# A change to a kernel

A Trainium2 kernel in raw Bass. Each change is traced through the code before it is run; then its result is given, and at the end why.

## The inputs

From the reference program:

~~~python
kernel_name = 'mk_gnn_resnorm_d1_gnn_r8_da2d11'
~~~

The reference program's inputs, by name, type and shape:

~~~text
x: float32 [6250, 128]
src: int32 [100000]
dst: int32 [100000]
L0_gnn_W_msg_1: float32 [128, 128]
L0_gnn_b_msg_1: float32 [128]
L0_gnn_W_msg_2: float32 [128, 128]
L0_gnn_b_msg_2: float32 [128]
L0_gnn_W_msg_3: float32 [128, 128]
L0_gnn_b_msg_3: float32 [128]
L0_gnn_W_att_1: float32 [256, 1]
L0_gnn_b_att_1: float32 [1]
L0_gnn_W_att_2: float32 [256, 1]
L0_gnn_b_att_2: float32 [1]
L0_gnn_W_att_3: float32 [256, 1]
L0_gnn_b_att_3: float32 [1]
L0_gnn_W_c1: float32 [256, 128]
L0_gnn_b_c1: float32 [128]
L0_gnn_W_c2: float32 [128, 128]
L0_gnn_b_c2: float32 [128]
~~~

## The kernel

This version passes the check below. Parts that the changes do not touch are left out, as marked.

~~~python
import itertools
import math
import numpy as np
import concourse.bass as bass
import concourse.mybir as mybir
from contextlib import ExitStack
P = 128
HEADS = 3
WIN = 48
TILES = 2
GROUP = TILES * P
ROW = P + HEADS
CHUNK = 4
COLS = CHUNK * P
UNIT = 8
DONE = float(1 << 20)
# ... lines 17 to 20 left out
SUMS_AT = 64
FLT_MAX = 3.4028234663852886e38
EPS = 1e-5
DOWN = 2.0 ** 64
REACH = 40.0
HOT = 4
# ... lines 27 to 32 left out
TWO, THREE = 2, 3
# ... lines 34 to 56 left out
def gnn_program(nc, x, x_t, src, dst, w_first, w_rest, b_rows, table, hot_table, near_table, q_table, early_table, ok_table, out,
# ... lines 58 to 88 left out
        return sum(len(items_of(h)) for h in range(g))
# ... lines 90 to 122 left out
    with ctx:
# ... lines 124 to 131 left out
        x_cols = logits_or_x[:, 0:TWO * COLS].rearrange("p (j n) -> p j n", j=TWO)
        cap = sb("cap", [P, n_rows])
        acc = sb("acc", [P, HEADS + 1, n_pad])
        sums_all = acc[SUMS_AT:SUMS_AT + HEADS + 1, HEADS, :]
# ... lines 136 to 147 left out
        w3, wc2 = rest_w[:, 0:P], rest_w[:, 3 * P:4 * P]
        wc1 = rest_w[:, P:3 * P].rearrange("p (h f) -> p h f", h=2)
        w_logit = rest_w[:, 4 * P:4 * P + 2 * HEADS]
        bc1 = rest_w[:, 4 * P + 2 * HEADS:4 * P + 2 * HEADS + 1]
        row_b = sb("row_b", [P, 2 * P + 2 * HEADS])
        b3_all, bc2_all, b_logit = row_b[:, 0:P], row_b[:, P:2 * P], row_b[:, 2 * P:2 * P + 2 * HEADS]
        ident = sb("ident", [P, P])
# ... lines 155 to 184 left out
        v_fin = fin[:, 4 * COLS:5 * COLS].rearrange("p (i f) -> p i f", f=P)
        hidden = fin[:, 5 * COLS:6 * COLS]
# ... lines 187 to 189 left out
        node_sums = sb("node_sums", [P, 2, CHUNK, HEADS + 1])
        scale = sb("scale", [P, 2, CHUNK, HEADS])
# ... lines 192 to 260 left out
        bank = [ctx.enter_context(nc.psum_tensor(f"bank{i}", [P, 512], f32)) for i in range(8)]
        h1, at = area(0, 2, COLS)
        h2, at = area(at, 2, COLS)
        rows, at = area(at, THREE, CHUNK, ROW)
        T_RING = 5
        x_ring, at = area(at, T_RING, COLS)
        part_rest, at = area(at, n_blocks, HEADS)
# ... lines 268 to 287 left out
        s_wu = sem("s_wu")
# ... lines 289 to 351 left out
        with Straight(nc) as block:
            @block.sync
            def _(sp):
# ... lines 355 to 359 left out
                def store_rows(c):
# ... lines 361 to 365 left out
                    else:
                        to, of = table[c * COLS:n_nodes, :], rows[0:n, c % THREE, 0, :]
# ... lines 368 to 393 left out
            def _(act):
# ... lines 395 to 400 left out
                for s in range(n_chunks + 3):
                    if s < n_chunks:
# ... lines 403 to 410 left out
                        act.activation(h1[:, c % 2, 0:n], bank[L1_BANKS[c % 2]][:, 0:n], ACT.Relu,
                                       bias=b1[:, 0:1]).then_inc(s_h1, 1)
                    if 0 <= s - 3 < n_chunks:
                        d = s - 3
                        nb, m = blocks_of(d), min(nodes_of(d), P)
# ... lines 416 to 421 left out
            def _(dve):
# ... lines 423 to 444 left out
                for g in range(0, n_hot, CELL):
                    of = slice(g, min(g + CELL, n_hot)), slice(0, 1)
                    dve.memset(wide[of], float(width_of(g)))
                    last = dve.memset(cap[of], float(hot_nodes - width_of(g)))
# ... lines 449 to 456 left out
                for s in range(n_chunks + 2):
# ... lines 458 to 472 left out
                    if 0 <= s - 1 < n_chunks:
                        d = s - 1
                        nb, m = blocks_of(d), min(nodes_of(d), P)
# ... lines 476 to 517 left out
            def _(pe):
# ... lines 519 to 522 left out
                for s in range(n_chunks + 2):
# ... lines 524 to 541 left out
                    if 0 <= s - 2 < n_chunks:
# ... lines 543 to 549 left out
                        for i in range(blocks_of(c)):
# ... lines 551 to 553 left out
                            last = pe.matmul(bank[LOGIT_BANK + c % 2][0:m, i * 6:(i + 1) * 6],
# ... lines 555 to 557 left out
        gath, at = area(0, RING * CHUNK, ROW)
        short_most = max(len(u) * TILES * width_of(g) for u in again_order for g in u)
        n_wt = HEADS * max(THREE * short_most, TWO * columns_most)
        wt, at = area(at, 1, n_wt)
        mask, at = area(at, THREE, columns_most)
        logit, at = area(at, TWO, UNIT * HEADS)
        expo, at = area(at, TWO, UNIT * HEADS)
        a_col, at = area(at, THREE, UNIT, HEADS + 1)
        most = max(HOT_WIDTHS)
        start_hot, at = area(at, (hot_nodes + most) // 2)
        start_hot = start_hot.bitcast(bf16)
        tally_rows, at = area(at, most * (HEADS + 1) // 2)
# ... lines 570 to 574 left out
        hot_block, at = area(at, BLOCKS, 1 + ROW)
        assert at <= WORK
        Q_BANKS, SUM_BANKS, EXP_BANK, SIDE_BANKS = (1, 3), (0, 2), 4, (5, 6, 7)
        HOT_BANKS = SIDE_BANKS + (EXP_BANK,)
# ... lines 579 to 604 left out
        finals = [(sum(sizes[:c]), nb) for c, nb in enumerate(sizes)]
        FINAL_EVERY, FINAL_STEPS = (3, 3), 8
        LAST, LAST_FROM = len(finals) - 1, 2
        A, B, C = LAST - 3, LAST - 2, LAST - 1
# ... lines 609 to 613 left out
        U = len(first_order)
        final_at = []
# ... lines 616 to 620 left out
        ready = [at - 2 for at in final_at[:A]] + [expected_end(A), expected_end(B), expected_end(C), U - 1]
        final_tail = {
# ... lines 623 to 632 left out
        def line(c):
            return 2 if c == LAST else c % 2
        def user(c, n):
            return c - n if c < LAST else c - 2 * n
        def of(sems, c):
            return sems[int(c == LAST)]
        def rank(c):
            return c if c < LAST else 0
        def ahead(c):
            return range(c) if c < LAST else range(0)
        def least_node(i):
            return max([0] + [sum(finals[c]) * P for c in range(len(finals)) if ready[c] < i])
        node_limits = [0] * n_groups
        for i, u in enumerate(first_order):
# ... lines 647 to 650 left out
        assert n_groups <= (THREE - 1) * columns_most
# ... lines 652 to 703 left out
        s_ha = sem("s_ha")
        s_sum = sem("s_sum")
        s_acc = sem("s_acc")
# ... lines 707 to 709 left out
        s_xg = [sem(f"s_xg{j}") for j in range(3)]
        s_ft = [sem(f"s_ft{j}") for j in range(TWO)]
        s_fs = [sem(f"s_fs{j}") for j in range(TWO)]
        s_fu = [sem(f"s_fu{j}") for j in range(TWO)]
        s_fk = [sem(f"s_fk{j}") for j in range(TWO)]
        s_fv = [sem(f"s_fv{j}") for j in range(TWO)]
        s_fr = [sem(f"s_fr{j}") for j in range(TWO)]
        s_fh = [sem(f"s_fh{j}") for j in range(TWO)]
        s_f2 = [sem(f"s_f2{j}") for j in range(TWO)]
        s_fx = sem("s_fx")
        s_fy = [sem(f"s_fy{j}") for j in range(TWO)]
        s_fd = [sem(f"s_fd{j}") for j in range(TWO)]
        s_fi = [sem(f"s_fi{j}") for j in range(TWO)]
        s_fn = [sem(f"s_fn{j}") for j in range(TWO)]
        s_fo = [sem(f"s_fo{j}") for j in range(3)]
        s_last = sem("s_last")
        def final_banks(c):
# ... lines 727 to 733 stand in the diff
        ADDED = HEADS - 1
        def scaled_to(c, half):
            return sum(ADDED * finals[d][1] for d in ahead(c)) + ADDED * sum(len(b) for b in halves(c)[:half + 1])
        def all_scaled(c):
            return scaled_to(c, len(halves(c)) - 1)
        def rows_of_final(c, ring, of):
            b, nb = finals[c]
            at = first_slot(c)
            whole = min(nb, n_nodes // P - b)
# ... lines 743 to 746 left out
            if whole < nb:
# ... lines 748 to 750 left out
        x_late = shared[:, 0:sum(nb for _, nb in finals[B:]) * P].rearrange("p (i f) -> p i f", f=P)
        late_at = [sum(finals[d][1] for d in range(B, c)) for c in range(B, LAST + 1)]
        n_late = sum(finals[c][1] for c in range(B, LAST + 1))
        assert n_late * P <= TWO * HEADS * (P + 1)
        def x_of(c):
            nb = finals[c][1]
            if c >= B:
                return x_late[:, late_at[c - B]:late_at[c - B] + nb, :]
            return x_fin[:, c % 2, first_slot(c):first_slot(c) + nb, :]
        def late_bias(dve):
            dve.wait_ge(s_wu, 32)
            dve.wait_ge(s_xl, 32)
            here = x_late[:, 0:n_late, :]
            dve.tensor_tensor(here, here, bc2_all[:, :].unsqueeze(1).to_broadcast([P, n_late, P]),
# ... lines 765 to 782 stand in the diff
                                        sums_all[:, (b + i) * P:(b + i + 1) * P],
                                        ident[SUMS_AT:SUMS_AT + 4, SUMS_AT:SUMS_AT + 4])
                last.then_inc(of(s_ft, c), 1)
            elif step in (1, 2) and step <= len(halves(c)):
                half = step - 1
                if half >= 1:
                    pe.wait_ge(of(s_fv, c), scaled_to(c, half - 1))
                elif c < LAST:
                    pe.wait_ge(of(s_fs, c), 3 * c + 1)
                for i in halves(c)[half]:
                    to = bank[(FIRST_BANK, SECOND_BANK)[i % 2]]
                    nodes = slice((b + i) * P, (b + i + 1) * P)
                    for k in range(HEADS):
                        last = pe.matmul(to[:, k * P:(k + 1) * P], acc[:, k, nodes], wc1[:, 1, :],
                                         start=True, stop=True)
                last.then_inc(of(s_fu, c), 1)
            elif step == 3:
                if 1 <= c < LAST:
                    pe.wait_ge(of(s_fy, c), FINAL_Y * (c - 1) + 1)
                pe.wait_ge(s_xg[line(c)], 16 * (c // 2 + 1 if c < LAST else 1))
                pe.matmul(bank[THIRD_BANK][:, 0:nb * P], wc1[:, 0, :], x_cols[:, c % 2, at * P:(at + nb) * P],
                          start=True, stop=False)
                pe.wait_ge(of(s_fv, c), all_scaled(c))
                for i in range(nb):
                    last = pe.matmul(bank[THIRD_BANK][:, i * P:(i + 1) * P], v_fin[:, at + i, :], ident[:, :],
                                     start=False, stop=i == nb - 1)
                last.then_inc(of(s_fr, c), 1)
            elif step == 4:
                pe.wait_ge(of(s_fh, c), rank(c) + 1)
                for i in range(nb):
                    last = pe.matmul(bank[THIRD_BANK][:, i * P:(i + 1) * P],
# ... lines 814 to 820 stand in the diff
            if step in (2, 3) and step - 1 <= len(halves(c)):
                half = step - 2
                act.wait_ge(of(s_fu, c), halves_to(c, half))
                if half == 0:
                    act.wait_ge(of(s_fs, c), 3 * (rank(c) + 1))
                    if c >= 1:
                        act.wait_ge(s_fr[0], user(c, 1) + 1)
                for i in halves(c)[half]:
                    act.activation(v_fin[:, at + i, :], bank[(FIRST_BANK, SECOND_BANK)[i % 2]][:, 0:P], ACT.Copy,
                                   scale=scale[:, two, at + i, 0:1]).then_inc(of(s_fk, c), 1)
            elif step == 4:
                if c == 0:
                    act.wait_ge(s_wu, 32)
                act.wait_ge(of(s_fr, c), rank(c) + 1)
                if c >= 1:
                    act.wait_ge(s_f2[0], user(c, 1) + 1)
                act.activation(hidden[:, at * P:(at + nb) * P], bank[THIRD_BANK][:, 0:nb * P], ACT.Relu,
                               bias=bc1[:, 0:1]).then_inc(of(s_fh, c), 1)
            elif step == 6:
                act.wait_ge(of(s_fy, c), FINAL_Y * (rank(c) + 1))
                act.activation(spread[:, two, mine], moments[:, two, mine, 1], ACT.Ln,
                               bias=eps_col[:, 0:1], scale=1.0 / DOWN).then_inc(of(s_fd, c), 1)
                act.wait_ge(of(s_fd, c), 2 * rank(c) + 1)
                act.activation(spread[:, two, mine], spread[:, two, mine], ACT.Exp,
                               bias=down_col[:, 0:1], scale=-0.5).then_inc(of(s_fd, c), 1)
            elif step == 7 and c != C:
                act.wait_ge(of(s_fi, c), FINAL_FIT * (rank(c) + 1))
                for i in range(nb):
                    last = act.activation(y_fin[:, two, at + i, :], y_fin[:, two, at + i, :], ACT.Identity,
# ... lines 850 to 856 stand in the diff
            if step == 1:
                if c == 0:
                    dve.wait_ge(s_wu, 32)
                dve.wait_ge(of(s_ft, c), rank(c) + 1)
                if 1 <= c < LAST:
                    dve.wait_ge(of(s_fv, c), all_scaled(c - 1))
                sums = node_sums[:, two, mine, :]
                dve.tensor_scalar_max(sums, bank[turned_bank(c)][:, 0:nb * 4].rearrange(
                    "p (i j) -> p i j", j=4), 1.0).then_inc(of(s_fs, c), 1)
                dve.wait_ge(of(s_fs, c), 3 * rank(c) + 1)
                dve.reciprocal(sums, sums).then_inc(of(s_fs, c), 1)
                dve.wait_ge(of(s_fs, c), 3 * rank(c) + 2)
                dve.scalar_tensor_tensor(scale[:, two, mine, :], sums[:, :, 0:HEADS], 1.0 / HEADS,
                                         sums[:, :, HEADS:HEADS + 1].to_broadcast([P, nb, HEADS]),
                                         ALU.mult, ALU.mult).then_inc(of(s_fs, c), 1)
            elif step in (2, 3) and step - 1 <= len(halves(c)):
                half = step - 2
                blocks = halves(c)[half]
                dve.wait_ge(of(s_fk, c), sum(finals[d][1] for d in ahead(c)) + blocks[-1] + 1)
                dve.wait_ge(of(s_fs, c), 3 * (rank(c) + 1))
                done = scaled_to(c, half) - ADDED * len(blocks)
                for k in range(1, HEADS):
                    if k >= 2:
                        dve.wait_ge(of(s_fv, c), done + (k - 1) * len(blocks))
                    for i in blocks:
                        dve.scalar_tensor_tensor(v_fin[:, at + i, :],
                                                 bank[(FIRST_BANK, SECOND_BANK)[i % 2]][:, k * P:(k + 1) * P],
                                                 scale[:, two, at + i, k:k + 1], v_fin[:, at + i, :],
                                                 ALU.mult, ALU.add).then_inc(of(s_fv, c), 1)
            elif step == 4 and c < B:
                here = x_of(c)
                dve.wait_ge(s_xf[line(c)], 16 * pieces_to(c))
                dve.tensor_tensor(here, here, bc2_all[:, :].unsqueeze(1).to_broadcast([P, nb, P]),
                                  ALU.add).then_inc(s_fx, 1)
            elif step == 5:
                dve.wait_ge(of(s_f2, c), rank(c) + 1)
# ... lines 893 to 896 left out
                if c >= 2:
                    dve.wait_ge(s_fo[two], 16 * pieces_to(user(c, 2)))
                dve.tensor_tensor(y_fin[:, two, mine, :], bank[THIRD_BANK][:, 0:nb * P].rearrange(
                    "p (i f) -> p i f", f=P), x_of(c), ALU.add).then_inc(of(s_fy, c), 1)
                dve.wait_ge(of(s_fy, c), FINAL_Y * rank(c) + 1)
                for i in range(nb):
                    last = dve.bn_stats(stats[:, two, at + i, :], y_fin[:, two, at + i, :])
                last.then_inc(of(s_fy, c), 1)
                dve.wait_ge(of(s_fy, c), FINAL_Y * rank(c) + 2)
                for i in range(nb):
                    last = dve.bn_aggr(moments[:, two, at + i, :], stats[:, two, at + i, :])
                last.then_inc(of(s_fy, c), 1)
            elif step == 6:
                dve.wait_ge(of(s_fd, c), 2 * (rank(c) + 1))
                near, fit, done = spread[:, two, mine], refine[:, mine], FINAL_FIT * rank(c)
                dve.tensor_tensor(fit, near, near, ALU.mult).then_inc(of(s_fi, c), 1)
                dve.wait_ge(of(s_fi, c), done + 1)
                dve.scalar_tensor_tensor(fit, moments[:, two, mine, 1], EPS, fit, ALU.add,
                                         ALU.mult).then_inc(of(s_fi, c), 1)
                dve.wait_ge(of(s_fi, c), done + 2)
                dve.tensor_scalar(fit, fit, -0.5, 1.5, ALU.mult, ALU.add).then_inc(of(s_fi, c), 1)
                dve.wait_ge(of(s_fi, c), done + 3)
                dve.tensor_tensor(near, near, fit, ALU.mult).then_inc(of(s_fi, c), 1)
                if c != C:
                    dve.wait_ge(of(s_fi, c), done + 4)
                    dve.scalar_tensor_tensor(shift[:, two, mine], moments[:, two, mine, 0], -1.0, near, ALU.mult,
                                             ALU.mult).then_inc(of(s_fi, c), 1)
            elif step == 7 and c == C:
                dve.wait_ge(of(s_fi, c), FINAL_FIT * rank(c) + 4)
                for i in range(nb):
                    last = dve.tensor_scalar(y_fin[:, two, at + i, :], y_fin[:, two, at + i, :],
                                             moments[:, two, at + i, 0:1], spread[:, two, at + i:at + i + 1],
                                             ALU.subtract, ALU.mult)
                last.then_inc(of(s_fn, c), 1)
        def final_sp(sp):
            def load(c):
                if c >= 2:
                    sp.wait_ge(s_fy[0], FINAL_Y * user(c, 2) + 1)
                    sp.wait_ge(s_fr[0], user(c, 2) + 1)
                if c < B:
                    for to, of_x in rows_of_final(c, x_fin, x):
                        sp.dma_start(to, of_x).then_inc(s_xf[line(c)], 16)
                b, nb = finals[c]
                at, n = first_slot(c) * P, min(nb * P, n_nodes - b * P)
                sp.dma_start(x_cols[:, c % 2, at:at + n], x_t[:, b * P:b * P + n]).then_inc(s_xg[line(c)], 16)
            def load_late():
                b = finals[B][0]
                whole = n_nodes // P - b
                left = n_nodes - (b + whole) * P
                assert whole == n_late - 1
# ... lines 947 to 949 left out
            def load_behind(c):
                for d in [c + 2] + [LAST] * (c + 2 == B):
                    if d < LAST or c + 2 == B:
                        load(d)
            def store(c):
                sp.wait_ge(of(s_fn, c), rank(c) + 1)
                for of_y, to in rows_of_final(c, y_fin, out):
                    sp.dma_start(to, of_y).then_inc(s_fo[line(c)], 16)
            def stored():
                for j in range(3):
                    sp.wait_ge(s_fo[j], 16 * pieces_to(max(c for c in range(len(finals)) if line(c) == j)))
            return load, load_late, load_behind, store, stored
        def edge_pass(first):
# ... lines 963 to 965 left out
            place = [sum(places[:i]) for i in range(n_units)]
            def taken(i, ring):
                return sum(at < place[i] + places[i] - ring for at in place) - 1
            def uses(i, ring):
                return sum(place[n] % ring == place[i] % ring for n in range(i + 1))
            def groups_to(i):
                return sum(len(u) for u in order[:i + 1])
# ... lines 973 to 976 left out
            n_long = sum(n > 1 for n in places)
            assert all(n > 1 for n in places[:n_long])
# ... lines 979 to 989 left out
            def early_rows(k):
                at = (place[early_units[k]] + 1) % RING * CHUNK
                return gath[:, at:at + CHUNK, 0:P]
# ... lines 993 to 1001 left out
            def rows_of(i):
                at = place[i] % RING * CHUNK
                return gath[:, at:at + n_tiles(i), :]
            def tiles_at(i, h):
                return 0 if h and early(i) is not None else max(0, min(CHUNK, n_tiles(i) - h * CHUNK))
            def rows_landed(eng, i):
                for h in range(places[i]):
# ... lines 1009 to 1011 left out
                    eng.wait_ge(s_gath[slot], 16 * sum(tiles_at(n, k) for n in range(i + 1) for k in range(places[n])
                                                       if (place[n] + k) % RING == slot))
            def near_of(i):
                at = place[i] % NEAR * COLS
                return near[:, at:at + len(order[i]) * GROUP]
            def near_landed(eng, i):
                eng.wait_ge(s_near[place[i] % NEAR], 16 * uses(i, NEAR))
            def q_landed(eng, i):
                eng.wait_ge(s_qw[i % Q_RING], 16 * sum(len(order[n]) for n in range(i % Q_RING, i + 1, Q_RING)))
            def final_steps(i):
                if not first:
# ... lines 1023 to 1030 stand in the diff
            def made_by(i, dve):
                return sum(-(-n_tiles(n) // CHUNK) for n in range(i) if by_dve(n) == dve)
            def distances_made(eng, step):
                eng.wait_ge(s_dist if first else s_prep, step)
            def prepared(eng, step):
                eng.wait_ge(s_prep, step if first else step + DIST_STEPS)
            def one_hot_ready(eng, i):
                if by_dve(i):
                    eng.wait_ge(s_eq, made_by(i + 1, True))
                else:
# ... lines 1041 to 1052 left out
            with Straight(nc) if first else nc.Block() as block:
                @block.gpsimd
                def _(pool):
# ... lines 1056 to 1059 left out
                    for n, u in enumerate(order):
                        if taken(n, RING) >= 0:
                            pool.wait_ge(s_sum, groups_to(taken(n, RING)))
                        for j, g in enumerate(u):
                            if j >= pair and early(n) is not None:
                                continue
                            for h in range(TILES):
# ... lines 1067 to 1070 left out
                                ).then_inc(s_gath[(place[n] + t // CHUNK) % RING], 16)
# ... lines 1072 to 1074 left out
                def _(sp):
                    def load_near(i):
# ... lines 1077 to 1080 left out
                        sp.dma_start(near_of(i), near_table[at:at + n].partition_broadcast(WIN)).then_inc(
                            s_near[place[i] % NEAR], 16)
                    window = window_registers(sp, most=lambda g: P * (n_blocks + 1) - 1, from_row=q_row)
                    def load_q(i):
                        if i >= Q_RING:
                            sp.wait_ge(s_q, i - Q_RING + 1)
                        for j, g in enumerate(order[i]):
                            sp.dma_start(q_eye[:, slot(i, j), 0:PARTS],
                                         q_table[bass.ds(window(g), WIN, step=n_blocks + 1), :]).then_inc(s_qw[i % Q_RING], 16)
# ... lines 1090 to 1110 left out
                    full = sum(at + n <= NEAR for at, n in zip(place, places))
# ... lines 1112 to 1124 left out
                    for at in range(-AHEAD, n_steps):
# ... lines 1126 to 1138 left out
                        if first and HOT_STORES <= at < HOT_STORES + HEADS:
# ... lines 1140 to 1142 left out
                            for h in range(HOT):
                                to = (k * HOT + h) * P
                                sp.dma_start(column(hot_table[to:to + P]),
                                             powers[:, h, HEADS + k:HEADS + k + 1]).then_inc(s_hl, 16)
                        if first and at == HOT_AT - 4:
                            sp.wait_ge(s_hl, 16 * HEADS * HOT)
                            sp.wait_ge(s_left, len(LEFT_STEPS) + 2)
                            sp.wait_ge(s_e2, EARLY)
                            sp.dma_start(hot_b[:, :, :].rearrange("p k d -> p (k d)"),
                                         hot_table[:].partition_broadcast(P)).then_inc(s_hl, 16)
                        if first and 0 <= at - HOT_AT + 2 < n_blocks:
                            load_block(at - HOT_AT + 2)
                        if first and at == hot_end:
                            sp.wait_ge(s_hm, n_blocks)
                            for c in range(2):
# ... lines 1158 to 1166 stand in the diff
                    for j in range(Q_RING):
                        q_landed(sp, n_units - 1 - (n_units - 1 - j) % Q_RING)
                @block.tensor
                def _(pe):
                    even = bank[SIDE_BANKS[0]]
                    distances_made(pe, 2)
                    for r in range(n_rows):
                        last = pe.transpose(even[0:1, r * P:(r + 1) * P], win_col[:, r:r + 1], ident[:, :])
                    last.then_inc(s_ptr, 1)
                    if first:
                        distances_made(pe, 3)
                        for h in range(TILES):
                            pe.transpose(bank[h][:, 0:P], dist[:, 0, h * P:(h + 1) * P],
                                         ident[:, :]).then_inc(s_ptr, 1)
                        prepared(pe, 1 + ROW_STEPS + TILES)
                        pe.wait_ge(s_eye, 1)
                    def edge_q(i):
# ... lines 1184 to 1187 left out
                        elif first and q_bank(i) == EARLY_BANK:
# ... lines 1189 to 1192 left out
                        for t in range(n_tiles(i)):
                            last = pe.matmul(from_q(i)[:, t, :], near_of(i)[:, t * P:(t + 1) * P],
                                             q_eye[:, slot(i, t // TILES), 0:PARTS + width(i)],
                                             start=t == 0 if k is not None else True, stop=k is None)
                        if k is not None:
                            for t in range(CHUNK):
                                last = pe.matmul(from_q(i)[:, CHUNK + t, 0:HEADS], early_x[:, t * P:(t + 1) * P],
                                                 w_logit[:, 0:HEADS], start=False, stop=t == CHUNK - 1)
                        last.then_inc(s_q, 1)
                    def turn_early(k):
# ... lines 1203 to 1205 left out
                        for t in range(CHUNK):
                            last = pe.transpose(bank[EARLY_BANK][:, t * P:(t + 1) * P], early_h[:, t * P:(t + 1) * P],
                                                ident[:, :])
                        last.then_inc(s_eturn, 1)
# ... lines 1210 to 1215 left out
                    def third_early(k):
                        pe.wait_ge(s_eh2, k + 1)
                        for t in range(CHUNK):
                            last = pe.matmul(bank[EARLY_BANK][:, t * P:(t + 1) * P], early_h[:, t * P:(t + 1) * P],
                                             w3[:, :], start=True, stop=True)
                        last.then_inc(s_e3, 1)
                    def add_edges(i):
                        sums, rows_here, w = bank[SUM_BANKS[i % TWO]], rows_of(i), width(i)
# ... lines 1224 to 1226 left out
                        if i >= TWO:
                            pe.wait_ge(s_acc, groups_to(i - TWO))
                        for j in range(len(order[i])):
                            at = j * (HEADS + 1) * w
                            for h in range(TILES):
                                t = j * TILES + h
                                pe.matmul(sums[:, at:at + HEADS * w], rows_here[:, t, 0:P], wt_of(i)[:, t, :],
                                          start=h == 0, stop=h == TILES - 1)
                        for j in range(len(order[i])):
                            at = j * (HEADS + 1) * w
                            for h in range(TILES):
                                t = j * TILES + h
# ... lines 1239 to 1244 stand in the diff
                            pe.wait_ge(s_lo, g // TWO + 1)
                            for j, (begin, end) in enumerate(items_of(g)):
                                item, w = items_to(g) + j, width_of(g)
                                if item >= FOUR:
                                    pe.wait_ge(s_cadd, item - FOUR + 1)
                                if item == LEFT_NEXT:
                                    pe.wait_ge(s_left, len(LEFT_STEPS) + 1)
                                for h in range(TILES):
                                    t = g * TILES + h
# ... lines 1254 to 1257 left out
                    def hot_edges(b):
                        m = block_nodes(b)
                        if b == 0:
                            pe.wait_ge(s_cadd, n_items)
                            for h in range(HOT):
                                pe.matmul(bank[HOT_BANKS[h]][:, 0:HEADS * (P + 1)], zero_col[:, 0:1].to_broadcast([P, P]),
                                          zero_col[:, 0:1].to_broadcast([P, HEADS * (P + 1)]), start=True, stop=False)
                        pe.wait_ge(s_hr, HEADS * (b + 1))
                        for k in range(HEADS):
                            pe.wait_ge(s_hw, HEADS * b + k + 1)
                            for h in range(HOT):
                                last = pe.matmul(bank[HOT_BANKS[h]][:, k * (P + 1):(k + 1) * (P + 1)],
# ... lines 1270 to 1272 left out
                        last.then_inc(s_hm, 1)
                    def turn_hot():
                        pe.wait_ge(s_hd, 2)
                        for h in range(HOT):
                            pe.wait_ge(s_hc, h + 1)
                            to = bank[HOT_BANKS[h]]
                            for k in range(HEADS):
                                pe.transpose(to[:, k * P:(k + 1) * P], hot_out[:, h, k, 1:1 + P], ident[:, :])
                            sums = to[SUMS_AT:SUMS_AT + HEADS + 1, HEADS * P:(HEADS + 1) * P]
                            for d in range(most):
                                at = most - d + h * P
                                pe.matmul(sums, tally_rows[0:n_hot, d, :], start_hot[0:n_hot, at:at + P],
                                          start=d == 0, stop=False)
                            pe.matmul(sums[0:HEADS, :], hot_out[:, h, :, 0], ident[:, :], start=False,
# ... lines 1287 to 1290 left out
                    for i in range(n_steps):
# ... lines 1292 to 1306 left out
                        if i == LEFT_PE:
# ... lines 1308 to 1310 left out
                            pe.transpose(bank[LEFT_BANK][0:1, 0:P], least[:, :], ident[:, :]).then_inc(s_least, 1)
# ... lines 1312 to 1315 left out
                        for c, step in final_steps(i):
                            final_pe(pe, c, step, groups_to(ready[c]))
                @block.scalar
                def _(act):
# ... lines 1320 to 1322 left out
                    def scale_rows(b):
# ... lines 1324 to 1330 left out
                        for k in range(HEADS):
                            act.activation(hot_scaled[0:m, b % TWO, k, :], hot_block[0:m, b % BLOCKS, 0:1 + P], ACT.Copy,
                                           scale=powers[0:m, b, k:k + 1]).then_inc(s_hr, 1)
                    def one_hot(i):
# ... lines 1335 to 1338 left out
                        for h in range(-(-n // COLS)):
                            here = near_of(i)[:, h * COLS:min((h + 1) * COLS, n)]
                            act.activation(here, here, ACT.Abs, bias=less_col[0:WIN, 0:1]).then_inc(s_gap, 1)
                            act.wait_ge(s_gap, before + h + 1)
                            act.activation(here, here, ACT.Relu, bias=one_col[0:WIN, 0:1],
                                           scale=-1.0).then_inc(s_hot, 1)
# ... lines 1345 to 1350 left out
                    def low_hots(step):
# ... lines 1352 to 1354 left out
                        for a in counted(step)[::TWO]:
# ... lines 1356 to 1358 left out
                            for g in groups:
                                for h in range(TILES):
                                    t = g * TILES + h
                                    act.activation(hot_lo[:, t % HOT_RING, :], iota16[:, 0:P], ACT.Abs,
                                                   bias=lo_t[:, g, h:h + 1], scale=-1.0).then_inc(s_lod, 1)
                            at, n = a * TILES % HOT_RING, len(groups) * TILES
                            act.wait_ge(s_lod, (groups[-1] + 1) * TILES)
                            here = hot_lo[:, at:at + n, :]
                            act.activation(here, here, ACT.Relu, bias=one_col[:, 0:1], scale=-1.0).then_inc(s_lo, 1)
                    def tally(n):
# ... lines 1369 to 1374 left out
                        act.activation(same[cell, :], hit[cell, 0, :], ACT.Abs, bias=columns[cell, d:d + 1],
                                       scale=-1.0).then_inc(s_tally, 1)
# ... lines 1377 to 1379 left out
                    def mask_copy(i):
                        act.wait_ge(s_qs, i + 1)
                        if i >= THREE:
                            act.wait_ge(s_sum, groups_to(i - THREE))
# ... lines 1384 to 1389 left out
                    def hidden_early(k, layer):
                        ready, bias, made = ((s_e1, b1, s_eh1), (s_e2, b2, s_eh2))[layer]
                        act.wait_ge(ready, k + 1)
                        act.activation(early_h, bank[EARLY_BANK][:, 0:COLS], ACT.Relu, bias=bias).then_inc(made, 1)
                    def relu_early(k):
                        act.wait_ge(s_erow, k + 1)
                        act.activation(early_rows(k), early_rows(k), ACT.Relu).then_inc(s_emsg, 1)
# ... lines 1397 to 1440 left out
                def _(dve):
# ... lines 1442 to 1453 left out
                    if first:
# ... lines 1455 to 1458 left out
                        for least_of_run, n in limit_runs:
                            last = dve.memset(limit[0:1, at:at + n], float(least_of_run))
# ... lines 1461 to 1493 left out
                    def add_counts(g):
# ... lines 1495 to 1498 left out
                        for j, (begin, end) in enumerate(items_of(g)):
# ... lines 1500 to 1503 left out
                            here = counts[:, begin:end, bass.ds(start, w)]
# ... lines 1505 to 1528 left out
                    def hot_weights(b, k):
                        m = block_nodes(b)
                        if b == 0 and k == 0:
                            dve.wait_ge(s_hl, 16 * (HEADS * HOT + 1))
# ... lines 1533 to 1536 left out
                        dve.scalar_tensor_tensor(hot_wt[0:m, b % THREE, k, :], hot_b[0:m, k, :], inverse[0:m, b, k:k + 1],
                                                 counts[0:m, b, :], ALU.max, ALU.mult).then_inc(s_hw, 1)
# ... lines 1539 to 1560 left out
                    def add_hot(done):
                        dve.wait_ge(s_acc, done)
                        for h in range(HOT):
# ... lines 1564 to 1566 left out
                            dve.tensor_tensor(acc[:, 0:HEADS, nodes], acc[:, 0:HEADS, nodes],
                                              of[:, 0:HEADS * P].rearrange("p (k d) -> p k d", k=HEADS),
                                              ALU.add).then_inc(s_ha, 1)
                            dve.tensor_tensor(sums_all[:, nodes], sums_all[:, nodes],
                                              of[SUMS_AT:SUMS_AT + HEADS + 1, HEADS * P:(HEADS + 1) * P],
                                              ALU.add).then_inc(s_ha, 1)
                        dve.wait_ge(s_ha, 2 * HOT)
                    def one_hot(i):
                        n = len(order[i]) * GROUP
                        near_landed(dve, i)
                        for h in range(-(-n // COLS)):
                            here = near_of(i)[:, h * COLS:min((h + 1) * COLS, n)]
                            dve.tensor_scalar(here, here, less_col[0:WIN, 0:1], 0.0, ALU.add,
                                              ALU.is_equal).then_inc(s_eq, 1)
                    def left(step):
# ... lines 1582 to 1584 left out
                        if step == 0:
                            last = dve.tensor_tensor(hit[:, :, :], dst_left[:, :, :],
                                                     win_col[:, :].unsqueeze(2).to_broadcast([P, n_rows, GROUP]),
                                                     ALU.subtract)
                        elif step == 1:
                            last = dve.tensor_tensor(hit[:, :, :], hit[:, :, :],
                                                     (wide_first if first else wide)[:, :].unsqueeze(2).to_broadcast(
                                                         [P, n_rows, GROUP]), ALU.is_lt)
                        elif step == 2:
                            last = dve.scalar_tensor_tensor(dst_left[:, :, :], hit[:, :, :], DONE, dst_left[:, :, :],
                                                            ALU.mult, ALU.add)
                        else:
                            last = dve.tensor_reduce(least[:, :], dst_left[:, :, :].rearrange("p r e -> p (r e)"),
                                                     AX, ALU.min)
                        last.then_inc(s_left, 1)
# ... lines 1600 to 1610 left out
                    def logits_of(i):
# ... lines 1612 to 1614 left out
                        dve.tensor_reduce(mine, from_q(i)[:, :, 0:PARTS].rearrange("p t (j k) -> p t k j", j=3),
                                          AX, ALU.add).then_inc(s_qs, 1)
                        rows_landed(dve, i)
                        dve.wait_ge(s_qs, i + 1)
                        if early(i) is not None:
                            n = CHUNK
                        dve.tensor_tensor(mine[:, 0:n, :], mine[:, 0:n, :], rows_of(i)[:, 0:n, P:ROW],
                                          ALU.add).then_inc(s_lg, 1)
                    def rows_early(k):
# ... lines 1624 to 1626 left out
                        if before >= 0:
                            dve.wait_ge(s_sum, groups_to(before))
                        dve.tensor_tensor(early_rows(k), bank[EARLY_BANK][:, 0:COLS].rearrange("p (t f) -> p t f", f=P),
                                          b3_all[:, :].unsqueeze(1).to_broadcast([P, CHUNK, P]),
                                          ALU.add).then_inc(s_erow, 1)
                    def weights(i):
                        n, w = n_tiles(i), width(i)
                        dve.wait_ge(s_exp, i + 1)
                        if wt_user(i) >= 0:
                            dve.wait_ge(s_sum, groups_to(wt_user(i)))
# ... lines 1637 to 1641 left out
                        dve.tensor_tensor(wt_of(i).rearrange("p t (k w) -> p t k w", w=w),
                                          from_q(i)[:, :, PARTS:PARTS + w].unsqueeze(2).to_broadcast([P, n, HEADS, w]),
                                         a_col[:, i % THREE, 0:n, 0:HEADS].unsqueeze(3).to_broadcast(
                                              [P, n, HEADS, w]), ALU.mult).then_inc(s_wt, 1)
                    def add_sums(i):
# ... lines 1647 to 1649 left out
                        dve.wait_ge(s_sum, groups_to(i))
                        if first and i == hot_end + ZERO_STEPS:
                            dve.wait_ge(s_spare, len(spare_pieces))
                        for j, g in enumerate(order[i]):
                            start = window(g)
                            done = groups_to(i) - len(order[i]) + j
                            if done >= 1:
                                dve.wait_ge(s_acc, done)
                            sums, at = bank[SUM_BANKS[i % TWO]], j * (HEADS + 1) * w
                            here = acc[:, :, bass.ds(start, w)]
                            dve.tensor_tensor(here, here, sums[:, at:at + (HEADS + 1) * w].rearrange(
                                "p (k w) -> p k w", w=w), ALU.add).then_inc(s_acc, 1)
# ... lines 1662 to 1666 left out
                    for i in range(n_steps):
# ... lines 1668 to 1671 left out
                            logits_of(i + 1)
                        if first and i <= COUNT_STEPS:
                            count_step(i)
                        if early_turn(i) is not None and i % EARLY_EVERY == 0 and early_turn(i) >= 1:
                            rows_early(early_turn(i) - 1)
                        if i + 1 < n_units:
                            weights(i + 1)
                        if hot_step:
                            hot_weights(i - HOT_AT - 1, 1)
                        if i + AHEAD < n_units and by_dve(i + AHEAD):
# ... lines 1682 to 1687 stand in the diff
                            add_sums(i)
                        if first and i == BOUND_AT:
                            bound()
                        if first and i == OK_AT:
                            use_powers()
                        if first and i == LATE_AT:
                            late_bias(dve)
                        for c, step in final_steps(i):
                            final_dve(dve, c, step)
                        if first and i == hot_end:
                            copy_hot()
                        if first and i == hot_end + 1:
                            add_hot(groups_to(i - 1))
# ... lines 1701 to 1717 left out
        edge_pass(first=True)
# ... lines 1719 to 1721 left out
        with nc.body("pass_again", valid_engines=mybir.ALL_ENGINES):
# ... lines 1723 to 1726 left out
            with nc.Block() as block:
                @block.tensor
                def _(pe):
                    for c in range(len(finals)):
                        for step in range(FINAL_STEPS):
                            final_pe(pe, c, step, None)
                @block.scalar
                def _(act):
                    for c in range(len(finals)):
                        for step in range(FINAL_STEPS):
                            final_act(act, c, step)
                @block.vector
                def _(dve):
                    late_bias(dve)
                    for c in range(len(finals)):
                        for step in range(FINAL_STEPS):
                            final_dve(dve, c, step)
                @block.sync
                def _(sp):
# ... lines 1746 to 1749 left out
                    for c in range(len(finals)):
# ... lines 1751 to 1782 left out
def kernel(**inputs):
# ... lines 1784 to 1791 left out
    table = nc.dram_tensor("message_table", (n, ROW), mybir.dt.float32, kind="Internal").ap()
# ... lines 1793 to 1803 left out
~~~

## The check

Each version is built for the chip and then run in the instruction-level simulator with its race detector on. The run must end, and the outputs must be finite and agree with the reference within bounds. A version can fail by a data race, a semaphore race, a deadlock, NaN or inf, wrong values, a read of memory that it has not written, or a refusal by the build. The simulator fills memory that was never written with NaN and refuses most reads of bytes that still belong to an earlier tile. The race detector takes semaphore waits and drains, with what follows from them, as order. Queue order serves between TensorE's matmuls and transposes, except in the row-tile case below; on another engine it does not order a compute instruction's write after an earlier compute instruction's read, whatever the distance. It also counts as data races, when nothing orders them, two engines on one PSUM bank and 32-partition quadrant, reads included; two matmuls from different row tiles of one tiling mode into one bank and quadrant; and two Pool instructions in which different Q7 cores both read or both write the same 16 partitions, the cores being counted from each operand's start partition. A wait on an engine's compute instruction covers its earlier compute instructions. Most reads of SBUF or PSUM bytes last written under another tensor's name are refused, padding included.

## Change 1, to the kernel above

~~~diff
--- before.py
+++ after.py
@@ -727,7 +727,18 @@
             return (EXP_BANK, EXP_BANK, Q_BANKS[0]) if c == LAST else SIDE_BANKS
         def turned_bank(c):
             return Q_BANKS[1] if c == LAST else SIDE_BANKS[0]
+        WIDE_STEPS = FINAL_STEPS + 1
+        PACKED = SIDE_BANKS[0:2] + (EXP_BANK,)
+        TURNED = 512 - 4 * CHUNK
+        assert CHUNK * HEADS * P == len(PACKED) * 512 and (HEADS + 1) * TILES * WIN <= TURNED
+        def packed(i, k):
+            at = (i * HEADS + k) * P
+            return bank[PACKED[at // 512]][:, at % 512:at % 512 + P]
+        def steps_of(c):
+            return WIDE_STEPS if c < A else FINAL_STEPS
         def halves(c):
+            if c < A:
+                return [range(finals[c][1])]
             return [range(a, min(a + 2, finals[c][1])) for a in range(0, finals[c][1], 2)]
         def halves_to(c, half):
             return sum(len(halves(d)) for d in ahead(c)) + half + 1
@@ -765,18 +776,52 @@
                               ALU.add).then_inc(s_fxl, 1)
         def pieces_to(c):
             return sum(len(rows_of_final(d, x_fin, x)) for d in range(c + 1) if line(d) == line(c))
+        def wide_turn(pe, c, summed, to):
+            b, nb = finals[c]
+            if c == 0:
+                pe.wait_ge(s_wu, 32)
+                pe.wait_ge(s_ha, 2 * HOT)
+            pe.wait_ge(s_acc, summed)
+            for i in range(nb):
+                last = pe.transpose(to[:, TURNED + i * 4:TURNED + (i + 1) * 4], sums_all[:, (b + i) * P:(b + i + 1) * P],
+                                    ident[SUMS_AT:SUMS_AT + 4, SUMS_AT:SUMS_AT + 4])
+            return last
+        def wide_pe(pe, c, step):
+            b, nb = finals[c]
+            if step == 1:
+                if c >= 1:
+                    pe.wait_ge(s_fv[0], all_scaled(c - 1))
+                for i in range(nb):
+                    for k in range(HEADS):
+                        last = pe.matmul(packed(i, k), acc[:, k, (b + i) * P:(b + i + 1) * P], wc1[:, 1, :],
+                                         start=True, stop=True)
+                last.then_inc(s_fu[0], 1)
+            elif step == 4:
+                if c >= 1:
+                    pe.wait_ge(s_fy[0], FINAL_Y * (c - 1) + 1)
+                pe.wait_ge(s_xg[line(c)], 16 * (c // 2 + 1))
+                to = bank[SIDE_BANKS[2]]
+                pe.matmul(to[:, 0:nb * P], wc1[:, 0, :], x_cols[:, c % 2, 0:nb * P], start=True, stop=False)
+                pe.wait_ge(s_fv[0], all_scaled(c))
+                for i in range(nb):
+                    last = pe.matmul(to[:, i * P:(i + 1) * P], v_fin[:, i, :], ident[:, :], start=False, stop=i == nb - 1)
+                last.then_inc(s_fr[0], 1)
+            elif step == 5:
+                pe.wait_ge(s_fh[0], c + 1)
+                for i in range(nb):
+                    last = pe.matmul(bank[SIDE_BANKS[2]][:, i * P:(i + 1) * P], hidden[:, i * P:(i + 1) * P], wc2[:, :],
+                                     start=True, stop=True)
+                last.then_inc(s_f2[0], 1)
         def final_pe(pe, c, step, summed):
+            if c < A:
+                return wide_pe(pe, c, step)
             b, nb = finals[c]
             at = first_slot(c)
             FIRST_BANK, SECOND_BANK, THIRD_BANK = final_banks(c)
             if step == 0:
-                if c == 0:
-                    pe.wait_ge(s_wu, 32)
                 if summed is not None:
-                    if c == 0:
-                        pe.wait_ge(s_ha, 2 * HOT)
                     pe.wait_ge(s_acc, summed)
-                if 1 <= c < LAST:
+                if c < LAST:
                     pe.wait_ge(of(s_fv, c), all_scaled(c - 1))
                 for i in range(nb):
                     last = pe.transpose(bank[turned_bank(c)][:, i * 4:(i + 1) * 4],
@@ -814,7 +859,29 @@
                                      hidden[:, (at + i) * P:(at + i + 1) * P], wc2[:, :], start=True, stop=True)
                 last.then_inc(of(s_f2, c), 1)
         FINAL_Y, FINAL_FIT = 3, 5
+        def wide_act(act, c, step):
+            nb, two = finals[c][1], c % 2
+            if step == 2:
+                act.wait_ge(s_fu[0], halves_to(c, 0))
+                act.wait_ge(s_fs[0], 3 * (c + 1))
+                if c >= 1:
+                    act.wait_ge(s_fr[0], c)
+                for i in range(nb):
+                    act.activation(v_fin[:, i, :], packed(i, 0), ACT.Copy,
+                                   scale=scale[:, two, i, 0:1]).then_inc(s_fk[0], 1)
+            elif step == 5:
+                if c == 0:
+                    act.wait_ge(s_wu, 32)
+                act.wait_ge(s_fr[0], c + 1)
+                if c >= 1:
+                    act.wait_ge(s_f2[0], c)
+                act.activation(hidden[:, 0:nb * P], bank[SIDE_BANKS[2]][:, 0:nb * P], ACT.Relu,
+                               bias=bc1[:, 0:1]).then_inc(s_fh[0], 1)
+            elif step in (7, 8):
+                narrow_act(act, c, step - 1)
         def final_act(act, c, step):
+            (wide_act if c < A else narrow_act)(act, c, step)
+        def narrow_act(act, c, step):
             nb, two, at = finals[c][1], c % 2, first_slot(c)
             mine = slice(at, at + nb)
             FIRST_BANK, SECOND_BANK, THIRD_BANK = final_banks(c)
@@ -850,7 +917,38 @@
                                           bias=shift[:, two, at + i:at + i + 1],
                                           scale=spread[:, two, at + i:at + i + 1])
                 last.then_inc(of(s_fn, c), 1)
+        def wide_sums(dve, c, of):
+            nb, two = finals[c][1], c % 2
+            if c == 0:
+                dve.wait_ge(s_wu, 32)
+            if c >= 2:
+                dve.wait_ge(s_fv[0], all_scaled(c - 2))
+            sums = node_sums[:, two, 0:nb, :]
+            dve.tensor_scalar_max(sums, of[:, TURNED:TURNED + nb * 4].rearrange("p (i j) -> p i j", j=4),
+                                  1.0).then_inc(s_fs[0], 1)
+            dve.wait_ge(s_fs[0], 3 * c + 1)
+            dve.reciprocal(sums, sums).then_inc(s_fs[0], 1)
+            dve.wait_ge(s_fs[0], 3 * c + 2)
+            dve.scalar_tensor_tensor(scale[:, two, 0:nb, :], sums[:, :, 0:HEADS], 1.0 / HEADS,
+                                     sums[:, :, HEADS:HEADS + 1].to_broadcast([P, nb, HEADS]),
+                                     ALU.mult, ALU.mult).then_inc(s_fs[0], 1)
+        def wide_dve(dve, c, step):
+            nb, two = finals[c][1], c % 2
+            if step in (2, 3):
+                blocks = range(nb)[(step - 2) * TWO:(step - 1) * TWO]
+                dve.wait_ge(s_fk[0], sum(finals[d][1] for d in ahead(c)) + blocks[-1] + 1)
+                done = all_scaled(c) - ADDED * (nb - blocks[0])
+                for k in range(1, HEADS):
+                    if k >= 2:
+                        dve.wait_ge(s_fv[0], done + (k - 1) * len(blocks))
+                    for i in blocks:
+                        dve.scalar_tensor_tensor(v_fin[:, i, :], packed(i, k), scale[:, two, i, k:k + 1], v_fin[:, i, :],
+                                                 ALU.mult, ALU.add).then_inc(s_fv[0], 1)
+            elif step in (5, 6, 7):
+                narrow_dve(dve, c, step - 1)
         def final_dve(dve, c, step):
+            (wide_dve if c < A else narrow_dve)(dve, c, step)
+        def narrow_dve(dve, c, step):
             nb, two, at = finals[c][1], c % 2, first_slot(c)
             mine = slice(at, at + nb)
             FIRST_BANK, SECOND_BANK, THIRD_BANK = final_banks(c)
@@ -1023,8 +1121,10 @@
                     return []
                 if i in final_tail:
                     return final_tail[i]
-                here = [(c, i - at) for c, at in enumerate(final_at) if 0 <= i - at < FINAL_STEPS]
+                here = [(c, i - at) for c, at in enumerate(final_at) if 0 <= i - at < steps_of(c)]
                 return [e for e in here if e[1] == 1] + [e for e in here if e[1] != 1]
+            def turned_in(i):
+                return [c for c in range(A) if first and final_at[c] == i]
             n_steps = n_units
             def by_dve(i):
                 return first
@@ -1158,9 +1258,9 @@
                                 load(c)
                             load_late()
                         for c, step in final_steps(at):
-                            if step == 5:
+                            if step == steps_of(c) - 3:
                                 load_behind(c)
-                            if step == FINAL_STEPS - 1:
+                            if step == steps_of(c) - 1:
                                 store(c)
                     for i in range(n_units - NEAR, n_units):
                         near_landed(sp, i)
@@ -1239,6 +1339,8 @@
                                 last = pe.matmul(sums[SUMS_AT:SUMS_AT + HEADS + 1, at + HEADS * w:at + HEADS * w + w],
                                                  a_col[:, i % THREE, t, :], mask_of(i)[:, t, :],
                                                  start=h == 0, stop=h == TILES - 1)
+                        for c in turned_in(i):
+                            last = wide_turn(pe, c, groups_to(ready[c]), sums)
                         last.then_inc(s_sum, len(order[i]))
                     def count_edges(step):
                         for g in counted(step):
@@ -1682,6 +1784,9 @@
                             one_hot(i + AHEAD)
                         if hot_step:
                             hot_weights(i - HOT_AT - 1, 2)
+                        for c in turned_in(i - 1):
+                            dve.wait_ge(s_sum, groups_to(i - 1))
+                            wide_sums(dve, c, bank[SUM_BANKS[(i - 1) % TWO]])
                         if i >= 1:
                             add_sums(i - 1)
                         if i == n_units - 1:
~~~

### Trace

1. Hunks in order.
   - 727: adds `WIDE_STEPS` = 9, `PACKED` = banks (5, 6, 4), `TURNED` = 496, `packed`, `steps_of`. `halves(c)` becomes one range for c < A.
   - 765: adds `wide_turn` (transposes into a SUM bank, columns 496 up) and `wide_pe` (steps 1, 4, 5; `s_fu`, `s_fr`, `s_f2`). `final_pe` sends c < A to `wide_pe`, drops its c == 0 waits on `s_wu` and `s_ha`, and widens the `s_fv` wait to `c < LAST`.
   - 814: adds `wide_act`; the old body becomes `narrow_act`, with wide steps 7 and 8 mapped to 6 and 7.
   - 850: adds `wide_sums` (`s_fs`) and `wide_dve` (`s_fv`); the old body becomes `narrow_dve`, with wide steps 5, 6, 7 mapped to 4, 5, 6.
   - 1023: `final_steps` uses `steps_of`; adds `turned_in`.
   - 1158: the SP load and store steps move to 6 and 8 for wide finals.
   - 1239: `add_edges` calls `wide_turn` before the `s_sum` increment.
   - 1682: DVE calls `wide_sums` before `add_sums(i - 1)`.

2. Bank layout. `packed(i, k)` starts at (i*3+k)*128. (0,0) gives bank 5 column 0; (1,0) gives 384, still bank 5; (1,1) gives 512, bank 6 column 0; (2,2) gives 1024, bank 4 column 0; (3,2) gives 1408, bank 4 column 384. Twelve blocks fill exactly three banks, and none crosses a bank boundary.

3. Does `wide_turn` land on the edge sums? By the assertion, (HEADS+1)*TILES*WIN = 384 <= 496. Four blocks of 4 columns occupy 496 to 511. Bits may be cleared by the transposes' start, but the Trainium skill's PSUM page says that clears bits and not data. The sums groups have already closed with `stop=h == TILES - 1`, so the sums stand.

4. Does the new read share its bank with a running matmul? DVE does `dve.wait_ge(s_sum, groups_to(i - 1))`, and the increment sits on the last transpose of `add_edges(i - 1)`. The next PE user of that bank is unit i + 1, which waits `s_acc >= groups_to(i - 1)`, produced by `add_sums(i - 1)` after `wide_sums`. The bank is handed over both ways.

5. Does the wait in `wide_turn` close a cycle? With ready[c] = final_at[c] - 2, the wait is `s_acc >= groups_to(i - 2)`, the same value that `add_edges(i)` already waited for. For c = 0 there is also `s_ha >= 8`, moved earlier in the PE step. Its position against `edge_q` and `turn_hot` depends on lines 1292 to 1306 and 616 to 620, which are left out, so nothing is concluded from it.

6. Wide step 1 on PE waits for `s_fv >= all_scaled(c - 1)` when c >= 1. The DVE increments of `s_fv` follow `s_fk` waits, so they cover ACT's reads of `packed` too. For c = 0, the HOT banks (5, 6, 7, 4) were read by DVE in `add_hot`, and `s_ha >= 8` was waited for earlier on PE. Some other tenants of bank 4 are in left-out lines.

7. Counts in `wide_dve`, nb = 4. At c = 0, `all_scaled(0)` = 8. Step 2 has blocks 0, 1 and done = 8 - 8 = 0; k = 2 waits for 2. Step 3 has blocks 2, 3 and done = 8 - 4 = 4; k = 2 waits for 6. At c = 1 these become bases 8 and 12. The increments total 8 per final, so the count agrees. `s_fk` gains 4 per final against waits for 4c + 2 and 4c + 4, which agrees as well.

8. `s_fs`: `wide_sums` increments three times and waits for 3c+1 and 3c+2; `wide_act` step 2 waits for 3(c+1). At c = A the narrow code waits for 3*A+1 onwards, and A finals have given 3*A. The hand-over value is right.

9. `s_fu`: one increment per wide final, and `halves_to(c, 0)` = c + 1 for c < A. At c = A, `halves_to(A, 0)` = A + 1, since each earlier final has one half. `s_fr`, `s_fh`, `s_f2` each get one per final. These continue properly into the narrow finals.

10. `s_ft` is next: who raises it for the wide finals? Before the change every final ran `final_pe` step 0, ending in `last.then_inc(of(s_ft, c), 1)`. Now `if c < A: return wide_pe(pe, c, step)` leaves before that line. `wide_pe` raises only `s_fu`, `s_fr` and `s_f2`. `wide_turn` returns `last`, whose increment in `add_edges` is `last.then_inc(s_sum, len(order[i]))`. No wide path raises `s_ft`.

11. Who waits on it? `narrow_dve` step 1 keeps `dve.wait_ge(of(s_ft, c), rank(c) + 1)`. For c = A, `of` selects `s_ft[0]` because A < LAST, and `rank(A)` = A, so the wait is for A + 1. The only increments of `s_ft[0]` now are from A, B and C, one each. After A's step 0 it stands at 1.

12. Could A be 0, so that 1 suffices? A = LAST - 3, and `final_at[:A]` schedules the finals before A. The change exists for `c < A`, and with A = 0 the new path would never run; moreover the widened `if c < LAST` would then ask for `all_scaled(-1)`. The printed lines do not give the number, but the design presumes A >= 1. With A = 1 the wait is for 2 while the value is 1; with larger A the gap is A.

13. Could B's and C's turns fill the count? B's step 0 on PE first waits `s_fv >= all_scaled(A)`, and those increments come from DVE after A's step 1. DVE is stuck at that very wait. So `s_ft[0]` stays at 1: PE waits for DVE's `s_fv`, and DVE waits for PE's `s_ft`. A left-out line raising `s_ft` seems excluded, since the earlier exact count c + 1 was met by one increment per final.

14. Before that point, nothing in the wide finals waits on `s_ft`, so they proceed. `load_behind` at step 6 and `store` at step 8 match narrow steps 5 and 7 shifted by one; the `s_fy` and `s_fn` increments are kept by the mapped steps.

15. The `pass_again` body still loops `range(FINAL_STEPS)` = 0..7, and its printed block calls neither `wide_turn` nor `wide_sums`. There `wide_act` step 2 would wait for `s_fs` with no writer, and step 8 would not run. Whether that body executes depends on left-out lines, but it would also hang.

16. Weighing: layout, bank hand-over and the `s_fs`, `s_fv`, `s_fk`, `s_fu` counts hold. The `s_ft` count fails at final A in the first pass, on every schedule, before the `pass_again` fault can be met. The forecast is a hang: DVE should wait for `s_ft[0] >= A + 1` while it stays at 1, and PE then stops behind `s_fv`.

Verdict before the run: it deadlocks (chance of passing: 4 in 100).

### Result

The version failed with a data race.

~~~text
PsumBankConflict: PSUM bank conflict (core 0): DVE READ(bank6) and the earlier Activation READ(bank6) both use PSUM bank 6, partitions 0-31, and nothing orders them: the earlier instruction is Activation instruction #723 and engine DVE is only synchronized with Activation instructions through #722.
Prior Instruction I-10380 : ACT Activation out=[dt.float32@counts_set+2304:[[12544, 128], [1, 128]]] in=[dt.float32@bank6_set+256:[[512, 128], [1, 128]], 0, dt.float32@scale_set+6:[[24, 128], [1, 1]], 0] func=ActivationFunctionType.Copy  update:S[s_fk0]++1
Current Instruction I-14964 : DVE TensorScalarPtr out=[dt.float32@counts_set+2176:[[12544, 128], [1, 128]]] in=[dt.float32@bank6_set:[[512, 128], [1, 128]], dt.float32@scale_set+4:[[24, 128], [1, 1]], dt.float32@counts_set+2176:[[12544, 128], [1, 128]]] op0=AluOpType.mult reverse0=False op1=AluOpType.add reverse1=False apply_transpose=False is_tensor_scalar_addr=False is_scalar_tensor_tensor=True is_tensor_tensor_scan=False negate_second_output=False  update:S[s_fv0]++1
~~~

## Trying a fix

DVE reads `bank6` column 0, `packed(1, 1)`; ACT instruction #723 reads column 256, `packed(2, 0)`. The change packs block 1's heads 1 and 2 and block 2's head 0 into one bank. In wide step 2 `blocks[-1] + 1` is 2, so DVE waits for ACT's copies of blocks 0 and 1 only (#722), not block 2's. The wait must cover every copy in those banks; `nb` does. `narrow_dve` alternates banks by block, but its wait stands because it covers every copy of the half, and PE starts the next half only after `s_fv`. Other slips: `s_ft[0]` rises only from final A on, so its wait must drop A; `pass_again` needs turn, sums and nine steps, `s_fu` covering the turn. `final_tail` is left out and likely names no wide final, so leftover wide steps are kept before it.

~~~diff
--- before.py
+++ after.py
@@ -781,6 +781,8 @@
             if c == 0:
                 pe.wait_ge(s_wu, 32)
-                pe.wait_ge(s_ha, 2 * HOT)
-            pe.wait_ge(s_acc, summed)
+                if summed is not None:
+                    pe.wait_ge(s_ha, 2 * HOT)
+            if summed is not None:
+                pe.wait_ge(s_acc, summed)
             for i in range(nb):
                 last = pe.transpose(to[:, TURNED + i * 4:TURNED + (i + 1) * 4], sums_all[:, (b + i) * P:(b + i + 1) * P],
@@ -937,5 +939,5 @@
             if step in (2, 3):
                 blocks = range(nb)[(step - 2) * TWO:(step - 1) * TWO]
-                dve.wait_ge(s_fk[0], sum(finals[d][1] for d in ahead(c)) + blocks[-1] + 1)
+                dve.wait_ge(s_fk[0], sum(finals[d][1] for d in ahead(c)) + nb)
                 done = all_scaled(c) - ADDED * (nb - blocks[0])
                 for k in range(1, HEADS):
@@ -956,5 +958,5 @@
                 if c == 0:
                     dve.wait_ge(s_wu, 32)
-                dve.wait_ge(of(s_ft, c), rank(c) + 1)
+                dve.wait_ge(of(s_ft, c), rank(c) + 1 - (A if c < LAST else 0))
                 if 1 <= c < LAST:
                     dve.wait_ge(of(s_fv, c), all_scaled(c - 1))
@@ -1120,7 +1122,7 @@
                 if not first:
                     return []
+                here = [(c, i - at) for c, at in enumerate(final_at) if 0 <= i - at < steps_of(c)]
                 if i in final_tail:
-                    return final_tail[i]
-                here = [(c, i - at) for c, at in enumerate(final_at) if 0 <= i - at < steps_of(c)]
+                    return [e for e in here if e[0] < A and e not in final_tail[i]] + final_tail[i]
                 return [e for e in here if e[1] == 1] + [e for e in here if e[1] != 1]
             def turned_in(i):
@@ -1834,10 +1836,12 @@
                 def _(pe):
                     for c in range(len(finals)):
-                        for step in range(FINAL_STEPS):
+                        if c < A:
+                            wide_turn(pe, c, None, bank[SUM_BANKS[0]])
+                        for step in range(steps_of(c)):
                             final_pe(pe, c, step, None)
                 @block.scalar
                 def _(act):
                     for c in range(len(finals)):
-                        for step in range(FINAL_STEPS):
+                        for step in range(steps_of(c)):
                             final_act(act, c, step)
                 @block.vector
@@ -1845,5 +1849,8 @@
                     late_bias(dve)
                     for c in range(len(finals)):
-                        for step in range(FINAL_STEPS):
+                        if c < A:
+                            dve.wait_ge(s_fu[0], halves_to(c, 0))
+                            wide_sums(dve, c, bank[SUM_BANKS[0]])
+                        for step in range(steps_of(c)):
                             final_dve(dve, c, step)
                 @block.sync
~~~

DVE now starts on the packed banks only after all `nb` copies of ACT, which wait for nothing that DVE does later in that final, so the conflict goes without a cycle. The `s_ft[0]` wait becomes 1, 2, 3 for A, B, C, matching its increments. Risks are left-out tenants of bank 4, the unseen `final_tail` order, and semaphore resets before `pass_again`. The printed counts agree, which makes a pass somewhat likelier than not. Chance of passing: 62 in 100.

The patched version passed the check.

The run confirms the cure of the conflict; the patch was not run on a chip. Step 2 needs only 3 copies: "every copy in those banks" is three, as block 3's lies in bank 4, so `nb` gives up that overlap. "`narrow_dve` alternates banks by block" is false for LAST, whose two are `EXP_BANK`; its wait covers the whole half. The `final_tail` hunk guesses at left-out lines. No run tested the other hunks alone.

## Why change 1 failed

The rule stands in the check and in the Trainium skill's PSUM page: two engines on one bank and quadrant need an order, reads included. The old loop had it: DVE waited for a half's copies, and the next half's `s_fu` came only after `pe.wait_ge(of(s_fv, c), scaled_to(c, half - 1))`. Step 1 of `wide_pe`, with one `s_fu` for all blocks, removed that, while `wide_dve` still waited only for `blocks[-1] + 1` copies.

On a chip, not run, an overlap would harm: that page measured ScalarE-read with VectorE-read raising `PSUM_COLLISION` and returning wrong data.

The trace in hindsight. Step 2's numbers are right, but it stopped at "none crosses a bank boundary" and never asked which engine reads each bank. Step 7 then counted the `s_fk` waits, 4c + 2 and 4c + 4, as totals only; 4c + 2 leaves ACT's blocks 2 and 3 free to run beside DVE. Step 16's "bank hand-over" was therefore unsupported for `packed`.

The `s_ft` deadlock of steps 10 to 13 follows from the printed code, though no run shows it; the race was reported instead. The patched version takes A off that wait. Step 13 misplaced PE's stall: PE would stop first in A's step 1, at `pe.wait_ge(of(s_fs, c), 3 * c + 1)`, before B's step 0.

Step 14 overlooked `if i in final_tail: return final_tail[i]`, which returns before `steps_of` is consulted: a wide final whose ninth step falls on a tail unit would lose that step and its store, unless the tail lists it. The patched version adds such steps back; whether the failing schedule meets such a unit depends on left-out lines.

Step 15's `pass_again` hang was not seen in a run, and the printed lines do not say whether the check enters that body. The patched version supplies the turn, the sums and the ninth step there.

To carry over. When a change repacks PSUM blocks that two engines use, list for each bank which engines access it, and check that every two accesses by different engines to one bank and 32-partition quadrant are ordered, reads against reads included. When it also merges halves, look for the order that the old half-by-half waits gave.
